# A change to a kernel

A Trainium2 kernel in raw Bass. Each change is traced through the code before it is run; then its result is given, and at the end why.

## The inputs

From the reference program:

~~~python
kernel_name = 'mk_recurrent_d2_jaxref_r8_3c6b36'
~~~

The reference program's inputs, by name, type and shape:

~~~text
L0_attn_x: float32 [4, 512, 256]
L0_attn_W_q: float32 [256, 256]
L0_attn_W_kv: float32 [256, 256]
L0_attn_W_o: float32 [256, 256]
L0_ffn_router_w: float32 [64, 256]
L0_ffn_w_gate: float32 [64, 256, 96]
L0_ffn_w_up: float32 [64, 256, 96]
L0_ffn_w_down: float32 [64, 96, 256]
L1_attn_norm_w: float32 [256]
L1_attn_wq: float32 [2048, 256]
L1_attn_wk: float32 [2048, 256]
L1_attn_wv: float32 [2048, 256]
L1_attn_wo: float32 [256, 2048]
L1_attn_qA: float32 [16, 256]
L1_attn_qB: float32 [2048, 16]
L1_attn_kA: float32 [16, 256]
L1_attn_kB: float32 [2048, 16]
L1_attn_vA: float32 [16, 256]
L1_attn_vB: float32 [2048, 16]
L1_attn_oA: float32 [16, 2048]
L1_attn_oB: float32 [256, 16]
L1_ffn_gate_w: float32 [16, 256]
L1_ffn_sgate_w: float32 [1, 256]
L1_ffn_w13: float32 [16, 352, 256]
L1_ffn_w2: float32 [16, 256, 176]
L1_ffn_shared_gate_up_w: float32 [1408, 256]
L1_ffn_shared_down_w: float32 [256, 704]
~~~

## The kernel

This version passes the check below. Parts that the changes do not touch are left out, as marked.

~~~python
from contextlib import ExitStack
import concourse.bass as bass
import numpy as np
from concourse import mybir
F32 = mybir.dt.float32
BF16 = mybir.dt.bfloat16
U32 = mybir.dt.uint32
I32 = mybir.dt.int32
ALU = mybir.AluOpType
ACT = mybir.ActivationFunctionType
AX = mybir.AxisListType
P = 128
T = 2048
NB, SEQ, D = 4, 512, 256
NT = T // P
TPB = SEQ // P
DC = D // P
# ... lines 18 to 21 left out
SLOTS = E0 * CAP
FULL = 8192
H1, DH, RANK, WIN = 16, 128, 16, 64
GH = 4
NG = H1 // GH
# ... lines 27 to 34 stand in the diff
def constants():
    s = np.arange(P)
    c = {}
    c["ident"] = np.eye(P)
    c["tri"] = (s[:, None] <= s[None, :])
    c["tri_strict"] = (s[:, None] < s[None, :])
    c["iota"] = np.tile(s[None, :], (P, 1))
    c["pid"] = s[:, None]
    c["tile_id"] = np.tile(np.arange(NT)[None, :], (P, 1))
    n = np.arange(HD0)
    f = np.zeros((HD0, HD0))
    f[:, 0] = 0.25
    f[:, 8] = 0.25 * (-1.0) ** n
    for k in range(1, 8):
        f[:, k] = np.sqrt(2 / HD0) * np.cos(2 * np.pi * k * n / HD0)
        f[:, 8 + k] = np.sqrt(2 / HD0) * np.sin(2 * np.pi * k * n / HD0)
    back = f / 4 / np.sqrt(2)
    back[:, 0], back[:, 8] = f[:, 0] / 4, f[:, 8] / 4
    c["fwd"] = np.kron(np.eye(H0), f)
    c["back"] = np.kron(np.eye(H0), back)
    theta = (1.0 / 10000.0 ** (np.arange(DH // 2, dtype=np.float32) / np.float32(DH // 2))).astype(np.float32)
    ang = (np.arange(SEQ, dtype=np.float32)[None, :] * theta[:, None]).astype(np.float64)
    c["cos"] = np.concatenate([np.cos(ang), np.cos(ang)], 0)
    c["sin"] = np.concatenate([-np.sin(ang), np.sin(ang)], 0)
    q, k = s[:, None], np.arange(KW)[None, :] - WIN
    seen = (k <= q) & (k >= q - WIN + 1)
    c["mask_first"] = np.where(seen & (k >= 0), 0.0, -1e30)
    c["mask"] = np.where(seen, 0.0, -1e30)
    return {name: np.ascontiguousarray(a, dtype=np.float32) for name, a in c.items()}
def build(nc, io, dbg):
    ctx = ExitStack()
    with ctx:
        def sb(name, shape, dt=F32):
            return ctx.enter_context(nc.sbuf_tensor(name, shape, dt))
        def sem(name):
            return ctx.enter_context(nc.semaphore(name))
        def dram(name, shape, dt=F32):
            return nc.dram_tensor(name, shape, dt, kind="ExternalOutput" if name in dbg else "Internal").ap()
        xn_d = dram("xn_d", (T, D))
        y0_d = dram("y0_d", (SLOTS, D))
        wqk_d = dram("wqk_d", (NG, P, 2, DC, 512))
        xn2_d = dram("xn2_d", (T, D))
        y1_d = dram("y1_d", (XSLOTS, D))
        hT_d = dram("hT_d", (NT, P, DC, P))
        xT_d = dram("xT_d", (NT, P, DC, P))
# ... lines 80 to 88 left out
        x_sb = sb("x_sb", [P, NT, D])
        s_sb = sb("s_sb", [P, NT, D])
# ... lines 91 to 107 left out
        w4 = sb("w4", [P, NT, K1])
        gate1 = sb("gate1", [P, NT])
# ... lines 110 to 112 left out
        arena = sb("arena", [P, ARENA])
# ... lines 114 to 116 left out
            def take(self, parts, *shape, dt=F32):
                n = int(np.prod(shape))
                words = n if dt in (F32, U32, I32) else (n + 1) // 2
                a = arena[0:parts, self.at:self.at + words]
                self.at += words
                assert self.at <= ARENA, self.at
                if dt is not F32:
                    a = a.bitcast(dt)
                if len(shape) == 2:
                    a = a.rearrange("p (a b) -> p a b", a=shape[0])
                if len(shape) == 3:
                    a = a.rearrange("p (a b c) -> p a b c", a=shape[0], b=shape[1])
                if len(shape) == 4:
                    a = a.rearrange("p (a b c d) -> p a b c d", a=shape[0], b=shape[1], c=shape[2])
                return a
        ps = [ctx.enter_context(nc.psum_tensor(f"ps{k}", [P, 512], F32)) for k in range(8)]
        turn = {e: sem(f"turn_{e}") for e in ("pe", "act", "dve", "pool", "sp")}
        stage = sem("stage")
        STAGES = [0]
        def rest(eng, name):
            eng.sem_inc(turn[name], 1)
# ... lines 138 to 140 left out
        CR = 2
        def done(eng, s, t, per=1, cr=CR):
            eng.wait_ge(s, (t + 1 + cr) * per)
        def free(eng, s, t, per=1, cr=CR):
            eng.wait_ge(s, (t + 1) * per)
        AHEAD = 4
        LORA_ORDER = (2, 0, 1)
        def upto(eng, s, k):
            eng.wait_ge(s, k + 1 + AHEAD)
        names = {}
        def loop_sem(name, by, per=1, cr=CR):
            s = sem(name)
            names.setdefault(by, []).append((s, per * cr))
            return s
        class Landed:
            def __init__(self, name, n=1, buffers=2):
                self.s = [loop_sem(f"{name}{u}", "sp", 16 * n, 1) for u in range(buffers)]
                self.n, self.buffers = n, buffers
            def done(self, eng, t, u):
                eng.wait_ge(self.s[u], 16 * self.n // self.buffers * (t - u) + 32 * self.n)
            def free(self, eng, t, u):
                eng.wait_ge(self.s[u], 16 * self.n // self.buffers * (t - u) + 16 * self.n)
        consts_in, w0_in, wvo_in, wqk_in, lora_in, w0_mm = (
            sem(n) for n in ("consts_in", "w0_in", "wvo_in", "wqk_in", "lora_in", "w0_mm"))
        lora_mm, lora_add, lora_scaled, wqk_out = (sem(n) for n in ("lora_mm", "lora_add", "lora_scaled", "wqk_out"))
        x_in = sem("x_in")
        var_ready, std_ready, stats_ready = sem("var_ready"), sem("std_ready"), sem("stats_ready")
# ... lines 168 to 176 left out
        nrm_sq = sem("nrm_sq")
        chosen0, counted0, exp0_in, exp0_done, table0_in, table0_mm = (
            sem(n) for n in ("chosen0", "counted0", "exp0_in", "exp0_done", "table0_in", "table0_mm"))
# ... lines 180 to 188 left out
        xg_in = [sem(f"xg_in{u}") for u in range(4)]
# ... lines 190 to 199 left out
        yg_in = [sem(f"yg_in{u}") for u in range(2)]
        zeroed = sem("zeroed")
# ... lines 202 to 205 left out
        ohhi_ready, tab_tiles = sem("ohhi_ready"), sem("tab_tiles")
        xn2_ready = loop_sem("xn2_ready", "act")
        xn2_kept = loop_sem("xn2_kept", "dve")
        xn2_out = Landed("xn2_out")
        tr5_ps = loop_sem("tr5_ps", "pe")
        tr5_rd = loop_sem("tr5_rd", "act")
        tr5_out = Landed("tr5_out", 2)
        lg5_ps = loop_sem("lg5_ps", "pe")
        lg5_rd = loop_sem("lg5_rd", "dve")
        chosen, counted, ranked, exp5_in, exp5_done, table_in, table_mm = (
            sem(n) for n in ("chosen", "counted", "ranked", "exp5_in", "exp5_done", "table_in", "table_mm"))
        tabs_in = sem("tabs_in")
        h_in = Landed("h_in", 2)
# ... lines 219 to 236 left out
        w13_in = sem("w13_in")
        ic7_ready = loop_sem("ic7_ready", "pool", 1, AHEAD)
        xs_in = [sem(f"xs_in{u}") for u in range(4)]
# ... lines 240 to 242 left out
        sg1_ready = loop_sem("sg1_ready", "act", 1, AHEAD)
        h1_ready = loop_sem("h1_ready", "dve", 1, AHEAD)
        h1T_ps = loop_sem("h1T_ps", "pe", 1, AHEAD)
        h1T_rd = loop_sem("h1T_rd", "act", 1, AHEAD)
        y1_ps = loop_sem("y1_ps", "pe", 1, AHEAD)
# ... lines 248 to 261 stand in the diff
        g1_ready = loop_sem("g1_ready", "act")
        fin_ready = loop_sem("fin_ready", "dve")
        out_done = Landed("out_done")
        NC0 = NT * K0
        R1 = Region()
# ... lines 267 to 295 left out
        R1.at = at_ohe
        tab_rhs = R1.take(P, NC0, 2 * PAIRS, dt=BF16)
        R1.at = at_prod
        ohlo = R1.take(P, NC0, P, dt=BF16)
        R1.at = at_prod
        assert R1.at <= at_ohhi
        R1.at = at_ohhi
        mk0 = R1.take(P, NT, E0, dt=BF16)
        R1.at = at_prod
        ohs = [R1.take(P, NT, K0 // 2, E0, dt=BF16), R1.take(P, NT, K0 // 4, E0, dt=BF16)]
        R1.at = at_s2
# ... lines 307 to 310 left out
        R1.at = at_ohe
# ... lines 312 to 332 left out
        R5.at = at_end_w
# ... lines 334 to 339 left out
        lg5 = R5.take(P, 2, E1 + 1)
        mx5 = R5.take(P, 2, 8)
        mi5 = R5.take(P, 2, 8, dt=U32)
        lgA = R5.take(P, NT, E1 + 1)
        mxA = R5.take(P, NT, K1)
        idA = R5.take(P, NT, K1)
        end_of_4 = R5.at
        R5.at = 0
        exA = R5.take(P, NT, E1)
        zA = R5.take(P, NT)
        sgA = R5.take(P, NT)
        ohA = R5.take(P, NT, K1, E1, dt=BF16)
        mkA = R5.take(P, NT, E1, dt=BF16)
        cnt = [R5.take(P, NT, E1) for _ in range(3)]
        rank = R5.take(P, NT, E1)
        ntl_i = R5.take(P, E1, dt=I32)
        ntl = [R5.take(P, E1) for _ in range(3)]
        prodA = R5.take(P, NT, K1, E1)
        dstA = R5.take(P, NT * K1)
        tileA = R5.take(P, NT * K1)
        dstI = R5.take(P, NT * K1, dt=I32)
        loA = R5.take(P, NT * K1, dt=I32)
        hiA = R5.take(P, NT * K1, dt=I32)
        ohhiA = R5.take(P, NT * K1, XT, dt=BF16)
        tab5 = R5.take(P, NT * K1, 2 * XT, dt=BF16)
        tab5f = R5.take(P, XT)
        etmp = R5.take(1, XT, E1)
        etf = R5.take(1, XT)
        assert R5.at <= at_end_w
        R5.at = at_end_w + 2 * K0
        ohloA = R5.take(P, NT * K1, P, dt=BF16)
        R6 = Region()
        qk_c = R6.take(P, 2, SEQ)
        qk_s = R6.take(P, 2, SEQ)
        qr = R6.take(P, 2, SEQ)
        kr = R6.take(P, 2, WIN + SEQ)
        vv = [R6.take(P, TPB, GH * DH) for _ in range(2)]
        sm = R6.take(P, TPB, KW)
        mn = R6.take(P, TPB)
        pp = [R6.take(P, TPB, 2 * P) for _ in range(2)]
        rs = R6.take(P, TPB)
# ... lines 381 to 387 stand in the diff
        mask1 = R6.take(P, KW)
# ... lines 389 to 397 stand in the diff
        y1s = wv_flat[:, 4 * D:8 * D].rearrange("p (u d) -> p u d", u=4)
        yr = wv_flat[:, 8 * D:16 * D].rearrange("p (u k d) -> p u k d", u=2, k=K1)
        xsT = wo_flat[:, 0:4 * D].rearrange("p (u c n) -> p u c n", u=4, c=DC)
        mix1 = wo_flat[:, 4 * D:6 * D].rearrange("p (u d) -> p u d", u=2)
# ... lines 402 to 408 stand in the diff
        h1 = sb("h1", [P, 2, F1])
        block = ctx.enter_context(nc.Block())
        NPAIR = NB * NG // 2
        def by_pairs(eng, body):
# ... lines 413 to 418 stand in the diff
                with eng.Fori(0, GT // 2) as i:
                    for u in range(2):
                        t = GT * g + 2 * i + u
                        if g < NT // GT:
# ... lines 423 to 429 left out
        def over_tiles(eng, body):
            body(0, 0, first=True)
            with eng.Fori(0, NT // 2 - 1) as i:
                body(2 * i + 1, 1)
                body(2 * i + 2, 0)
            body(NT - 1, 1, last=True)
        def flat(a):
            return a.rearrange("p a b -> p (a b)")
        def row(a):
            return a.rearrange("p a b -> p (a b)")
        def credit(eng, name):
            for s, n in names.get(name, []):
                eng.sem_inc(s, n)
        def pipelined(front, back, eng):
            front(0, 0)
            with eng.Fori(0, NT // 2 - 1) as i:
# ... lines 446 to 453 left out
        def _(sp):
            credit(sp, "sp")
            sp.dma_start(x_sb[:, :, :], io["x"].rearrange("(n p) d -> p n d", p=P)).then_inc(x_in, 16)
            for k, name in enumerate(("wq0", "wkv0", "wo0T")):
                sp.dma_start(w0_raw[:, k], io[name].rearrange("(c p) n -> p c n", p=P)).then_inc(w0_in, 16)
            sp.dma_start(fwd, io["fwd"].rearrange("(c p) n -> p c n", p=P)).then_inc(w0_in, 16)
            sp.dma_start(back, io["back"].rearrange("(c p) n -> p c n", p=P)).then_inc(w0_in, 16)
            for t, name in ((ident, "ident"), (tri, "tri"), (iota, "iota"), (pid, "pid"), (tile_id, "tile_id"), (norm_w, "norm_w")):
                sp.dma_start(t[:, :], io[name]).then_inc(consts_in, 16)
            sp.dma_start(rtT[:, :, :], io["rtT"].rearrange("(c p) n -> p c n", p=P)).then_inc(consts_in, 16)
            sp.dma_start(gtT[:, :, :], io["gtT"].rearrange("(c p) n -> p c n", p=P)).then_inc(consts_in, 16)
            sp.dma_start(wv_sb[:, :, :], io["wvT"].rearrange("(c p) n -> p c n", p=P)).then_inc(wvo_in, 16)
            sp.dma_start(wo_sb[:, :, :], io["woT"].rearrange("(h p) n -> p h n", p=P)).then_inc(wvo_in, 16)
# ... lines 467 to 475 left out
            def load_experts(j, u):
                upto(sp, y0_ps, j - 4)
                for g, name in ((0, "w_gate"), (1, "w_up")):
                    sp.dma_start(wgu_e[:, u, 4 * g:4 * g + 4, :],
                                 io[name][bass.ds(2 * j, 2)].rearrange("e (c p) f -> p (e c) f", p=P)).then_inc(we_in.s[u], 16)
                sp.dma_start(wd_e[:, u], io["w_down"][bass.ds(2 * j, 2)].rearrange("e f d -> f e d")).then_inc(we_in.s[u], 16)
# ... lines 482 to 487 left out
            with sp.Fori(0, PAIRS // 4 - 1) as i:
# ... lines 489 to 491 left out
            for k in range(4):
                if k == 0:
                    load_experts(PAIRS - 1, 3)
                    sp.dma_start(lora_oa, io["oA"]).then_inc(lora_in, 16)
                    sp.dma_start(lora_ob, io["oBT"]).then_inc(lora_in, 16)
                    for j, (an, bn) in ((2, ("vA", "vBT")), (0, ("qA", "qBT")), (1, ("kA", "kBT"))):
                        sp.dma_start(lora_a[:, j], io[an]).then_inc(lora_in, 16)
                        sp.dma_start(lora_b[:, j], io[bn]).then_inc(lora_in, 16)
                    for j, wn in enumerate(("wqT", "wkT")):
                        sp.dma_start(wqk_raw[:, j], io[wn].rearrange("(c p) n -> p c n", p=P)).then_inc(wqk_in, 16)
                store_outputs(PAIRS - 4 + k, k)
            for u in range(4):
                y0_out.done(sp, PAIRS - 4 + u, u)
            stage_end(sp, 3)
            for dst, name in ((cos, "cos"), (sin, "sin"), (mask0, "mask_first"), (mask1, "mask")):
                sp.dma_start(dst, io[name]).then_inc(tabs_in, 16)
            with sp.Fori(0, NT // 2) as i:
                for u in range(2):
                    t = 2 * i + u
                    done(sp, xn2_ready, t)
                    sp.dma_start(xn2_d[bass.ds(t * P, P), :], xn2[:, u]).then_inc(xn2_out.s[u], 16)
                    done(sp, tr5_rd, t)
                    sp.dma_start(hT_d[bass.ds(t, 1)].rearrange("a p c n -> p (a c) n"), tr5[:, u, 0]).then_inc(tr5_out.s[u], 16)
                    sp.dma_start(xT_d[bass.ds(t, 1)].rearrange("a p c n -> p (a c) n"), tr5[:, u, 1]).then_inc(tr5_out.s[u], 16)
            for u in range(2):
                xn2_out.done(sp, NT - 2 + u, u)
                tr5_out.done(sp, NT - 2 + u, u)
            def load_group(n, g, b, gg):
                sp.dma_start(wqk[gg], wqk_d[bass.ds(g, 1)].rearrange("a p s c n -> p (a s) c n")).then_inc(h_in.s[gg], 16)
                sp.dma_start(hT[gg], hT_d[bass.ds(b * TPB, TPB)].rearrange("n p c t -> p n c t")).then_inc(h_in.s[gg], 16)
            sp.wait_ge(wqk_out, 16 * 8)
# ... lines 523 to 528 stand in the diff
                    load_group(2 * i + gg, 2 * (i % 2) + gg, i // 2, gg)
            stage_end(sp, 5)
# ... lines 531 to 541 stand in the diff
                    upto(sp, y1_rd, j)
                    sp.dma_start(y1_d[bass.ds(j * P, P), :], y1s[:, u]).then_inc(y1_out.s[u], 16)
            for u in range(4):
                y1_out.done(sp, XT - 4 + u, u)
            sp.sem_inc(y1_kept, 1)
# ... lines 547 to 560 stand in the diff
        def _(pe):
            credit(pe, "pe")
            pe.wait_ge(consts_in, 16 * 8)
            pe.wait_ge(w0_in, 80)
            for m in range(DC):
# ... lines 566 to 574 left out
            def front(t, u):
                done(pe, xn_ready, t)
                free(pe, xnT_rd, t)
# ... lines 578 to 580 left out
            def back_(t, u):
                done(pe, xnT_rd, t)
                free(pe, lg_rd, t)
                for c in range(DC):
                    pe.matmul(ps[4 + u][:, 0:E0], xnT[:, u, c], rtT[:, c, :], start=(c == 0), stop=(c == DC - 1))
                free(pe, qkv_rd, t)
# ... lines 587 to 591 left out
            def running_sum(b, tt):
                t = TPB * b + tt
# ... lines 594 to 596 left out
                for j in range(tt):
                    pe.matmul(out, ones[:, :], row(qkv[:, bass.ds(TPB * b + j, 1), D:2 * D]), start=(j == 0), stop=False)
                pe.matmul(out, tri[:, :], row(qkv[:, bass.ds(t, 1), D:2 * D]), start=(tt == 0), stop=True).then_inc(cum_ps, 1)
            def spectral(b, last_batch):
                for tt in range(TPB):
                    t, u = TPB * b + tt, tt % 2
# ... lines 603 to 704 left out
            pe.matmul(ps[5][:, 0:NT * E1], ones_bf[:, :], flat(mkA), start=True, stop=True).then_inc(counted, 1)
# ... lines 706 to 745 left out
            def attend(h, n, gg, hh):
# ... lines 747 to 749 left out
                for q in range(TPB):
# ... lines 751 to 759 left out
            def output(n, g, gg, valued):
                upto(pe, ot_rd, n * GH + GH - 1)
                upto(pe, v_rd, (n + valued) * TPB + TPB - 1)
# ... lines 763 to 770 left out
            h_in.done(pe, 0, 0)
            project(0, 0, 0)
            for q in range(TPB):
                values(0, 0, 0, q)
            project(1, 0, 1)
            upto(pe, v_rd, TPB - 1)
            scores(0, 0)
            def pair(i, last_pair):
                for k in range(2 * GH):
# ... lines 780 to 787 left out
                    elif not last_pair:
                        values(n + 1, 2 * ((i + 1) % 2), 0, hh)
                    attend(h, n, gg, hh)
                    if hh == GH - 1:
# ... lines 792 to 797 stand in the diff
            def rows_in(i, j, u):
                pe.wait_ge(xs_in[u], 16 * (i + 1))
                upto(pe, xsT_rd, j - 2)
                for c in range(DC):
                    last = pe.transpose(ps[u % 2][:, c * P:(c + 1) * P], xs[:, u, c * P:(c + 1) * P], ident[:, :])
                last.then_inc(xsT_ps, 1)
            def up_proj(e, lhs, bank):
                for c in range(DC):
                    last = pe.matmul(ps[bank][:, 0:2 * F1], lhs[:, c], w13[:, c, bass.ds(e, 1), :].rearrange("p a f -> p (a f)"),
                                     start=(c == 0), stop=(c == DC - 1))
                return last
            def turn_h(u):
                pe.transpose(ps[4 + u][:, 0:P], h1[:, u, 0:P], ident[:, :])
                return pe.transpose(ps[4 + u][0:F1 - P, P:2 * P], h1[:, u, P:F1], ident[:, :])
            def down_proj(e, u, bank, start, stop):
                pe.matmul(ps[bank][:, 0:D], h1T[:, u, 0:P], w2a[:, bass.ds(e, 1), :].rearrange("p a d -> p (a d)"),
                          start=start, stop=False)
                return pe.matmul(ps[bank][:, 0:D], h1T[0:F1 - P, u, P:2 * P],
                                 w2b[:, bass.ds(e, 1), :].rearrange("p a d -> p (a d)"), start=False, stop=stop)
            def routed_up(e, j, u):
                upto(pe, xsT_rd, j)
                upto(pe, h1_ready, j - 2)
                up_proj(e, xsT[:, u], 2 + u % 2).then_inc(gu1_ps, 1)
            def routed(i, k, last_tiles):
# ... lines 822 to 826 left out
                upto(pe, h1_ready, j)
                upto(pe, h1T_rd, j - 2)
                turn_h(k % 2).then_inc(h1T_ps, 1)
                if not (last_tiles and k == 3):
                    routed_up(e, j + 1, (k + 1) % 4)
                e = expert_of(j)
                upto(pe, h1T_rd, j)
                upto(pe, y1_rd, j - 2)
                down_proj(e, k % 2, 6 + k % 2, True, True).then_inc(y1_ps, 1)
# ... lines 836 to 875 stand in the diff
            act.wait_ge(var_ready, 1)
            nc.scalar.activation(tmpa, var, ACT.Sqrt).then_inc(std_ready, 1)
            stage_end(act, 0)
            def normed(t, u):
                free(act, xnT_ps, t)
                xn_stored.free(act, t, u)
                nc.scalar.activation(xn[:, u], row(x_sb[:, bass.ds(t, 1), :]), ACT.Identity,
                                     bias=nmr[:, bass.ds(t, 1)], scale=rstd[:, bass.ds(t, 1)]).then_inc(xn_ready, 1)
            def turned(t, u):
                done(act, xnT_ps, t)
                free(act, qkv_ps, t)
                nc.scalar.activation(flat(xnT[:, u]), ps[u][:, 0:D], ACT.Copy).then_inc(xnT_rd, 1)
            def qkv_out(t, u):
                done(act, qkv_ps, t)
                nc.scalar.activation(row(qkv[:, bass.ds(t, 1), :]), ps[2 + u][:, :], ACT.Copy).then_inc(qkv_rd, 1)
# ... lines 891 to 894 left out
            with act.Fori(0, NT // 2 - 2) as i:
# ... lines 896 to 906 left out
            done(act, ss_ready, NT - 1)
# ... lines 908 to 913 left out
            def spectral(b, last_batch):
                for tt in range(TPB):
                    t, u = TPB * b + tt, tt % 2
# ... lines 917 to 922 left out
                    nc.scalar.activation(row(s_sb[:, bass.ds(t, 1), :]), ps[4 + u][:, 0:D], ACT.Copy).then_inc(s0_rd, 1)
# ... lines 924 to 938 left out
            def gate_out(j, u):
                upto(act, gu_ps, j)
                upto(act, hm_ready, j - 4)
                nc.scalar.activation(sg0[:, u], ps[2 + u % 2][0:F0, 0:P], ACT.Silu).then_inc(sg_ready, 1)
# ... lines 943 to 962 left out
            def finish(t, u):
                done(act, mix_done, t)
                nc.scalar.activation(mix[:, u], mix[:, u], ACT.Silu).then_inc(g_ready, 1)
# ... lines 966 to 983 left out
            def follow(t, u):
# ... lines 985 to 992 left out
                tr5_out.free(act, t, u)
                free(act, lg5_ps, t)
# ... lines 995 to 998 left out
            nc.scalar.activation(flat(w4[:, :, :]), flat(w4[:, :, :]), ACT.Exp)
            nc.scalar.activation(sgA, lgA[:, :, E1], ACT.Exp, scale=-1.0)
# ... lines 1001 to 1009 left out
            def value_out(n, gg, q):
                upto(act, v_ps, n * TPB + q)
                nc.scalar.activation(vv[gg][:, q], ps[2][:, :], ACT.Copy).then_inc(v_rd, 1)
            def exponentials(h, u):
# ... lines 1014 to 1016 left out
                for q in range(TPB):
# ... lines 1018 to 1021 left out
            for q in range(TPB):
# ... lines 1023 to 1030 left out
                    if not (last_pair and k == 2 * GH - 1):
                        exponentials(h + 1, (k + 1) % 2)
                    if not (last_pair and gg):
                        value_out(n + 1, 1 - gg, hh)
            by_pairs(act, pair)
# ... lines 1036 to 1041 stand in the diff
                nc.scalar.activation(flat(xsT[:, u]), ps[u % 2][:, 0:D], ACT.Copy).then_inc(xsT_rd, 1)
            def gate_out(s_in, s_free, s_out, j, u):
                upto(act, s_in, j)
                upto(act, s_free, j - 2)
                nc.scalar.activation(sg1[:, u], ps[2 + u][:, 0:F1], ACT.Silu).then_inc(s_out, 1)
            def h_out(s_in, s_free, s_out, j, u):
                upto(act, s_in, j)
                upto(act, s_free, j - 2)
                nc.scalar.activation(h1T[:, u, 0:P], ps[4 + u][:, 0:P], ACT.Copy)
                nc.scalar.activation(h1T[0:F1 - P, u, P:2 * P], ps[4 + u][0:F1 - P, P:2 * P], ACT.Copy)
                act.drain().then_inc(s_out, 1)
            def routed(i, k, last_tiles):
# ... lines 1054 to 1056 left out
                h_out(h1T_ps, y1_ps, h1T_rd, j, k % 2)
                if not (last_tiles and k == 3):
                    gate_out(gu1_ps, h1_ready, sg1_ready, j + 1, (k + 1) % 2)
            rows_out(0, 0)
            rows_out(1, 1)
            gate_out(gu1_ps, h1_ready, sg1_ready, 0, 0)
            with act.Fori(0, XT // 4 - 1) as i:
                for k in range(4):
# ... lines 1065 to 1091 stand in the diff
            credit(dve, "dve")
            nc.vector.memset(ones[:, :], 1.0)
            nc.vector.memset(ones_bf[:, :], 1.0)
            dve.wait_ge(w0_mm, 1)
            for m in range(DC):
# ... lines 1097 to 1102 left out
            def statistics(at, times):
                dve.drain()
                nc.vector.tensor_tensor(tmpa[:, at], stat6[:, at, 1], stat6[:, at, 4], ALU.subtract)
                nc.vector.tensor_tensor(nmr[:, at], stat6[:, at, 1], stat6[:, at, 4], ALU.add)
                nc.vector.tensor_tensor(var[:, at], stat6[:, at, 2], stat6[:, at, 5], ALU.add)
                dve.drain()
                nc.vector.tensor_tensor(tmpa[:, at], tmpa[:, at], tmpa[:, at], ALU.mult)
                nc.vector.tensor_scalar(var[:, at], var[:, at], 1.0 / D, LN_EPS, ALU.mult, ALU.add)
                dve.drain()
                nc.vector.scalar_tensor_tensor(var[:, at], tmpa[:, at], 0.25, var[:, at], ALU.mult, ALU.add).then_inc(var_ready, 1)
# ... lines 1113 to 1115 left out
                nc.vector.scalar_tensor_tensor(nmr[:, at], nmr[:, at], -0.5, rstd[:, at], ALU.mult, ALU.mult)
            with dve.Fori(0, NT) as t:
                nc.vector.bn_stats(row(stat6[:, bass.ds(t, 1), :]), row(x_sb[:, bass.ds(t, 1), :]))
            statistics(slice(0, NT), 1)
            stage_end(dve, 0)
            def front(t, u):
                done(dve, qkv_ps, t)
# ... lines 1123 to 1125 left out
                nc.vector.tensor_copy(row(lgA0[:, bass.ds(t, 1), :]), lg[:, u])
                dve.drain()
                nc.vector.max_index(mi[:, u], mx[:, u], lg[:, u])
                nc.vector.tensor_copy(row(mxA0[:, bass.ds(t, 1), :]), mx[:, u])
                dve.drain()
                nc.vector.tensor_copy(idA0[:, bass.ds(t * K0, K0)], mi[:, u])
            def back_(t, u):
                done(dve, sq_ready, t)
                nc.vector.tensor_reduce(row(ss[:, bass.ds(t, 1), :]), sq[:, u].rearrange("p (g d) -> p g d", d=HD0), AX.X, ALU.add)\
# ... lines 1135 to 1201 left out
            def h_product(j, u):
                upto(dve, sg_ready, j)
                upto(dve, y0_ps, j - 4)
                nc.vector.tensor_tensor(hm0[:, u], ps[2 + u % 2][0:F0, P:2 * P], sg0[:, u], ALU.mult).then_inc(hm_ready, 1)
# ... lines 1206 to 1229 left out
            def finish(t, u):
# ... lines 1231 to 1235 left out
                nc.vector.bn_stats(row(stat6[:, bass.ds(t, 1), :]), row(x_sb[:, bass.ds(t, 1), :])).then_inc(x1_done, 1)
            def between(g):
# ... lines 1238 to 1253 left out
                for n in range(8 * g, 8 * g + 8):
# ... lines 1255 to 1260 left out
                    nc.vector.scalar_tensor_tensor(a, ps[4 + n % 4][:, :], 1.0 / RANK, a, ALU.mult, ALU.add).then_inc(lora_add, 1)
            def follow(t, u):
                done(dve, xn2_ready, t)
                nc.vector.tensor_copy(row(s_sb[:, bass.ds(t, 1), :]), xn2[:, u]).then_inc(xn2_kept, 1)
                done(dve, lg5_ps, t)
                nc.vector.tensor_copy(lg5[:, u], ps[2 + u][:, 0:E1 + 1]).then_inc(lg5_rd, 1)
# ... lines 1267 to 1335 left out
            nc.vector.tensor_tensor(ohhiA, iota_bf[:, 0:XT].unsqueeze(1).to_broadcast([P, NT * K1, XT]),
                                    hiA.unsqueeze(2).to_broadcast([P, NT * K1, XT]), ALU.is_equal).then_inc(ohhi_ready, 1)
# ... lines 1338 to 1359 left out
            def cosine(h, s):
                upto(dve, proj_mm, 2 * h + s)
                upto(dve, rope_done, 2 * h + s - 2)
                nc.vector.tensor_tensor(qk_c[:, s], ps[s][:, :], cos, ALU.mult).then_inc(cos_rd, 1)
            def turned(h, u, s):
# ... lines 1365 to 1367 left out
                nc.vector.tensor_tensor(dst, qk_c[:, s], qk_s[:, s], ALU.add).then_inc(rope_done, 1)
            def masked(h):
# ... lines 1370 to 1372 left out
                for q in range(TPB):
                    mask = mask0 if q == 0 else mask1
                    nc.vector.tensor_tensor_reduce(out=sm[:, q], in0=ps[3 + q // 2][:, (q % 2) * KW:(q % 2 + 1) * KW], in1=mask,
                                                   scale=-SCALE, scalar=3e38, op0=ALU.add, op1=ALU.min,
# ... lines 1377 to 1394 left out
            def pair(i, last_pair):
                for k in range(2 * GH):
# ... lines 1397 to 1412 left out
                    if hh == GH - 1:
                        for half in range(2):
                            upto(dve, op_ps, 2 * n + half)
                            a = s_sb[:, bass.ds(i // 2 * TPB + 2 * half, 2), :]
                            nc.vector.tensor_tensor(a, ps[2 if half == 0 else 7][:, :].rearrange("p (a d) -> p a d", a=2), a, ALU.add)\
                                .then_inc(op_rd, 1)
# ... lines 1419 to 1424 stand in the diff
                nc.vector.tensor_tensor(h1[:, u], sg1[:, u], ps[2 + u][:, F1:2 * F1], ALU.mult).then_inc(s_out, 1)
            def routed(i, k, last_tiles):
                j = 4 * i + k
                if not (last_tiles and k == 3):
                    product(sg1_ready, h1T_ps, h1_ready, j + 1, (k + 1) % 2)
                upto(dve, y1_ps, j)
                y1_out.free(dve, j, k)
                nc.vector.tensor_copy(y1s[:, k], ps[6 + k % 2][:, 0:D]).then_inc(y1_rd, 1)
            product(sg1_ready, h1T_ps, h1_ready, 0, 0)
            with dve.Fori(0, XT // 4 - 1) as i:
                for k in range(4):
# ... lines 1436 to 1480 stand in the diff
            stage_end(pool, 0)
            with pool.Fori(0, NT // 2) as i:
                for u in range(2):
                    t = 2 * i + u
                    done(pool, qkv_rd, t)
                    free(pool, ss_ready, t)
                    a = row(qkv[:, bass.ds(t, 1), :])
                    rest(pool, "pool")
                    nc.gpsimd.tensor_tensor(sq[:, u], a, a, ALU.mult).then_inc(sq_ready, 1)
            stage_end(pool, 1)
            def normalise(t, u):
                a = row(qkv[:, bass.ds(t, 1), :]).rearrange("p (h k) -> p h k", k=HD0)
                nc.gpsimd.tensor_tensor(a, a, row(ss[:, bass.ds(t, 1), :]).unsqueeze(2).to_broadcast([P, 2 * H0, HD0]), ALU.mult)\
                    .then_inc(qkn_ready, 1)
            def products(t, u):
# ... lines 1496 to 1499 left out
                q = row(qkv[:, bass.ds(t, 1), 0:D])
                q4, c4, a4, b4, y4 = v4(q), v4(cs[:, u]), v4(pa), v4(pb), v4(yy[:, u])
                nc.gpsimd.tensor_tensor(pa, q, cs[:, u], ALU.mult)
                nc.gpsimd.tensor_tensor(b4[:, :, 0], q4[:, :, 1], c4[:, :, 0], ALU.mult)
                nc.gpsimd.tensor_tensor(b4[:, :, 1], q4[:, :, 0], c4[:, :, 1], ALU.mult)
                pool.drain()
                nc.gpsimd.tensor_tensor(y4[:, :, 0], a4[:, :, 0], a4[:, :, 1], ALU.subtract)
                nc.gpsimd.tensor_tensor(y4[:, :, 1], b4[:, :, 0], b4[:, :, 1], ALU.add)
# ... lines 1508 to 1512 left out
            with pool.Fori(0, NT // 2 - 1) as i:
# ... lines 1514 to 1519 left out
            with pool.Fori(0, PAIRS // 4) as i:
# ... lines 1521 to 1530 left out
            with pool.Fori(0, NT // 2) as i:
                for u in range(2):
# ... lines 1533 to 1535 left out
                    nc.gpsimd.tensor_copy(ic4[:, u * K0:(u + 1) * K0].rearrange("p a b -> p (a b)"),
                                          row(dest[:, bass.ds(t, 1), :])).then_inc(ic4_ready, 1)
# ... lines 1538 to 1547 left out
            def sine(h):
                for s in range(2):
                    upto(pool, swap_rd, 2 * h + s)
                    rest(pool, "pool")
                    nc.gpsimd.tensor_tensor(qk_s[:, s], qk_s[:, s], sin, ALU.mult).then_inc(sin_done, 1)
            def normalized(h, u):
# ... lines 1554 to 1556 left out
                nc.gpsimd.tensor_tensor(a, a, ri.unsqueeze(2).to_broadcast([P, TPB, KW]), ALU.mult).then_inc(pn_done, 1)
# ... lines 1558 to 1569 left out
            with pool.Fori(0, XT // 4) as i:
# ... lines 1571 to 1579 left out
            with pool.Fori(0, NT // 2) as i:
                for u in range(2):
                    t = 2 * i + u
                    free(pool, sum_done, t)
                    rest(pool, "pool")
                    nc.gpsimd.tensor_copy(ic8[:, u], row(dest1[:, bass.ds(t, 1), :])).then_inc(ic8_ready, 1)
                    done(pool, ic8_ready, t)
                    rest(pool, "pool")
                    for k in range(K1):
                        pool.indirect_dma_start(yr[:, u, k], None, y1_d, bass.IndirectOffsetOnAxis(ap=ic8[:, u, k:k + 1], axis=0)).then_inc(yr_in[u], 16)
DEBUG = ()
def kernel(**inputs):
# ... lines 1592 to 1602 stand in the diff
        "rtT": a["L0_ffn_router_w"].T, "w_gate": a["L0_ffn_w_gate"], "w_up": a["L0_ffn_w_up"], "w_down": a["L0_ffn_w_down"],
        "norm_w": a["L1_attn_norm_w"].reshape(DC, P).T,
        "wqT": a["L1_attn_wq"].T, "wkT": a["L1_attn_wk"].T, "wvT": a["L1_attn_wv"].T, "woT": a["L1_attn_wo"].T,
# ... lines 1606 to 1612 stand in the diff
    nc = bacc.Bacc("TRN2", target_bir_lowering=False, num_devices=1)
    io = {k: nc.dram_tensor(f"in_{k}", v.shape, F32, kind="ExternalInput").ap() for k, v in laid.items()}
    io["out"] = nc.dram_tensor("out", (T, D), F32, kind="ExternalOutput").ap()
    build(nc, io, DEBUG)
    r = run_bass_kernel_spmd(nc, [{f"in_{k}": v for k, v in laid.items()}], core_ids=[0])
    return r.results[0]["out"].reshape(NB, SEQ, D)
~~~

## The check

Each version is built for the chip and then run in the instruction-level simulator with its race detector on. The run must end, and the outputs must be finite and agree with the reference within bounds. A version can fail by a data race, a semaphore race, a deadlock, NaN or inf, wrong values, a read of memory that it has not written, or a refusal by the build. The simulator fills memory that was never written with NaN and refuses most reads of bytes that still belong to an earlier tile.

## Change 1, to the kernel above

~~~diff
--- before.py
+++ after.py
@@ -27,8 +27,7 @@
 SCALE = DH ** -0.5
 RMS_EPS = 1e-6
 E1, K1, F1, FS = 16, 4, 176, 704
-NS = FS // F1
-EA = E1 + NS
+FC = -(-FS // P)
 XT = T * K1 // P + E1
 XSLOTS = XT * P
 KW = P + WIN
@@ -248,14 +247,14 @@
         y1_rd = loop_sem("y1_rd", "dve", 1, AHEAD)
         y1_out = Landed("y1_out", 1, 4)
         y1_kept = sem("y1_kept")
-        xT_in = Landed("xT_in", 1, 4)
-        xT_used = loop_sem("xT_used", "pe", 1, AHEAD)
+        shared_in = sem("shared_in")
+        xb_in = [sem(f"xb_in{u}") for u in range(2)]
+        xb_used = loop_sem("xb_used", "pe", 1, AHEAD)
         gus_ps = loop_sem("gus_ps", "pe", 1, AHEAD)
         sgs_ready = loop_sem("sgs_ready", "act", 1, AHEAD)
         hs_ready = loop_sem("hs_ready", "dve", 1, AHEAD)
-        hsT_ps = loop_sem("hsT_ps", "pe", 1, AHEAD)
-        hsT_rd = loop_sem("hsT_rd", "act", 1, AHEAD)
         ys_ps = loop_sem("ys_ps", "pe", 1, AHEAD)
+        ys_rd = loop_sem("ys_rd", "dve", 1, AHEAD)
         ic8_ready = loop_sem("ic8_ready", "pool")
         yr_in = [sem(f"yr_in{u}") for u in range(2)]
         sum_done = loop_sem("sum_done", "dve")
@@ -381,7 +380,9 @@
         ri = R6.take(P, TPB)
         pT = R6.take(P, 2, 2 * KW)
         oT = [R6.take(P, GH, SEQ) for _ in range(2)]
+        R6_gap = R6.at
         R6.at = max(R6.at, end_of_4)
+        R6_tail = R6.at
         cos = R6.take(P, SEQ)
         sin = R6.take(P, SEQ)
         mask0 = R6.take(P, KW)
@@ -389,9 +390,17 @@
         wqk = [R6.take(P, 2, DC, 512) for _ in range(2)]
         hT = [R6.take(P, TPB, DC, P) for _ in range(2)]
         R7 = Region()
-        w13 = R7.take(P, DC, EA, 2 * F1)
-        w2a = R7.take(P, EA, D)
-        w2b = R7.take(F1 - P, EA, D)
+        w13 = R7.take(P, DC, E1, 2 * F1)
+        w2a = R7.take(P, E1, D)
+        R7.at = max(R7.at, R6_gap)
+        sgw = R7.take(P, DC, 2 * FS)
+        sdw = R7.take(P, FC, D)
+        xb = R7.take(P, 2, TPB, DC, P)
+        assert R7.at <= R6_tail
+        hsT = R7.take(P, FC, SEQ)
+        w2b = R7.take(F1 - P, E1, D)
+        sgs = R7.take(P, 2, SEQ)
+        sh0 = R7.take(P, TPB, D)
         wv_flat = wv_sb[:, :, :].rearrange("p c n -> p (c n)")
         wo_flat = wo_sb[:, :, :].rearrange("p h n -> p (h n)")
         xs = wv_flat[:, 0:4 * D].rearrange("p (u d) -> p u d", u=4)
@@ -402,7 +411,6 @@
         h1T = wo_flat[:, 8 * D:10 * D].rearrange("p (u n) -> p u n", u=2)
         g1 = wo_flat[:, 10 * D:12 * D].rearrange("p (u d) -> p u d", u=2)
         fin = wo_flat[:, 6 * D:8 * D].rearrange("p (u d) -> p u d", u=2)
-        xT = wo_flat[:, 12 * D:16 * D].rearrange("p (u c n) -> p u c n", u=4, c=DC)
         ic7 = sb("ic7", [P, 4], U32)
         ic8 = sb("ic8", [P, 2, K1], U32)
         sg1 = sb("sg1", [P, 2, F1])
@@ -413,6 +421,7 @@
             with eng.Fori(0, NPAIR - 1) as i:
                 body(i, False)
             body(NPAIR - 1, True)
+        RESULT_AFTER = ((None, None, 0, 1), (1, 2, 3, 4))
         GT = 4
         def by_groups(eng, begin, finish, between, follow):
             for g in range(NT // GT + 1):
@@ -523,6 +532,13 @@
             for gg in range(2):
                 load_group(gg, gg, 0, gg)
             stage_end(sp, 4)
+            def load_batch(b):
+                sp.dma_start(xb[:, b % 2], xT_d[b * TPB:(b + 1) * TPB].rearrange("n p c t -> p n c t")).then_inc(xb_in[b % 2], 16)
+            load_batch(0)
+            load_batch(1)
+            sp.dma_start(sgw, io["sguT"].rearrange("(c p) f -> p c f", p=P)).then_inc(shared_in, 16)
+            sp.dma_start(sdw[:, 0:FC - 1], io["sdT"][0:(FC - 1) * P, :].rearrange("(c p) d -> p c d", p=P)).then_inc(shared_in, 16)
+            sp.dma_start(sdw[0:FS - (FC - 1) * P, FC - 1], io["sdT"][(FC - 1) * P:FS, :]).then_inc(shared_in, 16)
             with sp.Fori(1, NPAIR) as i:
                 for gg in range(2):
                     upto(sp, proj_mm, 2 * GH * (2 * i + gg - 1) - 1)
@@ -531,11 +547,8 @@
             sp.dma_start(w13, io["w13T"].rearrange("(c p) e f -> p c e f", p=P)).then_inc(w13_in, 16)
             sp.dma_start(w2a, io["w2T"][:, 0:P, :].rearrange("e f d -> f e d")).then_inc(w13_in, 16)
             sp.dma_start(w2b, io["w2T"][:, P:F1, :].rearrange("e f d -> f e d")).then_inc(w13_in, 16)
-            def load_xT(t, u):
-                upto(sp, xT_used, t - 4)
-                sp.dma_start(xT[:, u], xT_d[bass.ds(t, 1)].rearrange("a p c n -> p (a c) n")).then_inc(xT_in.s[u], 16)
-            for t in range(3):
-                load_xT(t, t)
+            upto(sp, xb_used, 0)
+            load_batch(2)
             with sp.Fori(0, XT // 4) as i:
                 for u in range(4):
                     j = 4 * i + u
@@ -547,14 +560,11 @@
             def store_out(t, u):
                 done(sp, fin_ready, t)
                 sp.dma_start(io["out"][bass.ds(t * P, P), :], fin[:, u]).then_inc(out_done.s[u], 16)
-            with sp.Fori(0, NT // 4 - 1) as i:
-                for k in range(4):
-                    load_xT(4 * i + k + 3, (k + 3) % 4)
-                    store_out(4 * i + k, k % 2)
-            for k in range(4):
-                if k == 0:
-                    load_xT(NT - 1, 3)
-                store_out(NT - 4 + k, k % 2)
+            upto(sp, xb_used, 1)
+            load_batch(3)
+            with sp.Fori(0, NT // 2) as i:
+                for u in range(2):
+                    store_out(2 * i + u, u)
             for u in range(2):
                 out_done.done(sp, NT - 2 + u, u)
         @block.tensor
@@ -792,6 +802,34 @@
                         output(n, 2 * (i % 2) + gg, gg, 0 if last_pair and gg else 1)
             by_pairs(pe, pair)
             stage_end(pe, 5)
+            def shared_up(b, c):
+                n, rows = FC * b + c, min(P, FS - c * P)
+                upto(pe, hs_ready, n - 2)
+                for g in range(2):
+                    for d in range(DC):
+                        last = pe.matmul(ps[2 * (c % 2) + g][0:rows, :], sgw[:, d, g * FS + c * P:g * FS + c * P + rows],
+                                         xb[:, bass.ds(b % 2, 1), :, d, :].rearrange("p a n t -> p (a n) t"),
+                                         start=(d == 0), stop=(d == DC - 1))
+                last.then_inc(gus_ps, 1)
+            def shared_down(b, k, after_routed):
+                t = TPB * b + k
+                upto(pe, hs_ready, FC * b + FC - 1)
+                upto(pe, ys_rd, t - TPB)
+                if after_routed:
+                    upto(pe, y1_rd, XT - 1)
+                for c in range(FC):
+                    rows = min(P, FS - c * P)
+                    last = pe.matmul(ps[4 + k][:, 0:D], hsT[0:rows, c, k * P:(k + 1) * P], sdw[0:rows, c], start=(c == 0), stop=(c == FC - 1))
+                last.then_inc(ys_ps, 1)
+            def shared(b, after_routed):
+                for c in range(FC):
+                    shared_up(b, c)
+                pe.sem_inc(xb_used, 1)
+                for k in range(TPB):
+                    shared_down(b, k, after_routed)
+            pe.wait_ge(shared_in, 48)
+            pe.wait_ge(xb_in[0], 16)
+            shared(0, False)
             pe.wait_ge(w13_in, 48)
             def expert_of(j):
                 return pe.value_load(etab[0:1, bass.ds(j, 1)], min_val=0, max_val=E1 - 1)
@@ -836,40 +874,15 @@
             rows_in(0, 0, 0)
             rows_in(0, 1, 1)
             routed_up(expert_of(0), 0, 0)
+            upto(pe, ys_rd, TPB - 1)
             with pe.Fori(0, XT // 4 - 1) as i:
                 for k in range(4):
                     routed(i, k, False)
             for k in range(4):
                 routed(XT // 4 - 1, k, True)
-            def shared_up(t, q, u):
-                n = NS * t + q
-                if q == 0:
-                    xT_in.done(pe, t, u)
-                upto(pe, hs_ready, n - 4)
-                up_proj(E1 + q, xT[:, u], q).then_inc(gus_ps, 1)
-            def shared(t, u, last_tile):
-                for q in range(NS):
-                    n = NS * t + q
-                    upto(pe, hs_ready, n)
-                    upto(pe, hsT_rd, n - 2)
-                    turn_h(q % 2).then_inc(hsT_ps, 1)
-                    if q == NS - 1:
-                        pe.sem_inc(xT_used, 1)
-                    if not (last_tile and q >= NS - 2):
-                        shared_up(t + (q + 2) // NS, (q + 2) % NS, (u + (q + 2) // NS) % 4)
-                    if q == 0:
-                        free(pe, sum_done, t)
-                    upto(pe, hsT_rd, n)
-                    down_proj(E1 + q, q % 2, 6 + u % 2, q == 0, q == NS - 1).then_inc(ys_ps, 1)
-            upto(pe, h1T_rd, XT - 1)
-            shared_up(0, 0, 0)
-            shared_up(0, 1, 0)
-            upto(pe, y1_rd, XT - 1)
-            with pe.Fori(0, NT // 4 - 1) as i:
-                for k in range(4):
-                    shared(4 * i + k, k, False)
-            for k in range(4):
-                shared(NT - 4 + k, k, k == 3)
+            for b in range(1, NB):
+                pe.wait_ge(xb_in[b % 2], 16 * (b // 2 + 1))
+                shared(b, True)
         @block.scalar
         def _(act):
             credit(act, "act")
@@ -1036,6 +1049,13 @@
             stage_end(act, 5)
             def evacuate(dst, src):
                 nc.scalar.activation(dst, src, ACT.Copy)
+            def shared_gate(b, c):
+                n, rows = FC * b + c, min(P, FS - c * P)
+                upto(act, gus_ps, n)
+                upto(act, hs_ready, n - 2)
+                nc.scalar.activation(sgs[0:rows, c % 2], ps[2 * (c % 2)][0:rows, :], ACT.Silu).then_inc(sgs_ready, 1)
+            for c in range(FC):
+                shared_gate(0, c)
             def rows_out(j, u):
                 upto(act, xsT_ps, j)
                 upto(act, gu1_ps, j - 4)
@@ -1065,27 +1085,19 @@
                     routed(i, k, False)
             for k in range(4):
                 routed(XT // 4 - 1, k, True)
-            def shared_gate(n, q):
-                upto(act, gus_ps, n)
-                upto(act, hs_ready, n - 2)
-                nc.scalar.activation(sg1[:, q % 2], ps[q][:, 0:F1], ACT.Silu).then_inc(sgs_ready, 1)
             def out_gate(t, u):
                 done(act, sum_done, t)
                 free(act, fin_ready, t)
                 nc.scalar.activation(g1[:, u], mix1[:, u], ACT.Silu).then_inc(g1_ready, 1)
-            def shared(t, u, first=False, last=False):
-                for q in range(NS):
-                    n = NS * t + q
-                    h_out(hsT_ps, ys_ps, hsT_rd, n, q % 2)
-                    if not (last and q >= NS - 2):
-                        shared_gate(n + 2, (q + 2) % NS)
-                    if q == 2 and not first:
-                        out_gate(t - 1, 1 - u)
-            upto(act, h1_ready, XT - 1)
-            shared_gate(0, 0)
-            shared_gate(1, 1)
-            upto(act, y1_ps, XT - 1)
-            over_tiles(act, shared)
+            for b in range(1, NB):
+                for c in range(FC):
+                    shared_gate(b, c)
+                    for k in range(TPB):
+                        if c == RESULT_AFTER[b == 1][k]:
+                            out_gate(TPB * (b - 1) + k, k % 2)
+                out_gate(TPB * b, 0)
+                out_gate(TPB * b + 1, 1)
+            out_gate(NT - 2, 0)
             out_gate(NT - 1, 1)
         @block.vector
         def _(dve):
@@ -1419,6 +1431,16 @@
                             dve.drain()
             by_pairs(dve, pair)
             stage_end(dve, 5)
+            def shared_product(b, c):
+                n, rows = FC * b + c, min(P, FS - c * P)
+                upto(dve, sgs_ready, n)
+                upto(dve, ys_ps, TPB * b - 1)
+                nc.vector.tensor_tensor(hsT[0:rows, c], sgs[0:rows, c % 2], ps[2 * (c % 2) + 1][0:rows, :], ALU.mult).then_inc(hs_ready, 1)
+            for c in range(FC):
+                shared_product(0, c)
+            for k in range(TPB):
+                upto(dve, ys_ps, k)
+                nc.vector.tensor_copy(sh0[:, k], ps[4 + k][:, 0:D]).then_inc(ys_rd, 1)
             def product(s_in, s_free, s_out, j, u):
                 upto(dve, s_in, j)
                 upto(dve, s_free, j - 2)
@@ -1436,45 +1458,45 @@
                     routed(i, k, False)
             for k in range(4):
                 routed(XT // 4 - 1, k, True)
-            def shared_product(n, q):
-                upto(dve, sgs_ready, n)
-                upto(dve, hsT_ps, n - 2)
-                nc.vector.tensor_tensor(h1[:, q % 2], sg1[:, q % 2], ps[q][:, F1:2 * F1], ALU.mult).then_inc(hs_ready, 1)
-            def add_routed(t, u, k):
+            def sum_up(t, k):
+                u = k % 2
+                dve.wait_ge(yr_in[u], 16 * K1 // 2 * (t - u) + 16 * K1)
+                free(dve, g1_ready, t)
+                if t < TPB:
+                    nc.vector.tensor_scalar(mix1[:, u], sh0[:, k], gate1[:, t:t + 1], None, ALU.mult)
+                else:
+                    upto(dve, ys_ps, t)
+                    nc.vector.tensor_scalar(mix1[:, u], ps[4 + k][:, 0:D], gate1[:, t:t + 1], None, ALU.mult).then_inc(ys_rd, 1)
+                for j in range(K1):
+                    dve.drain()
+                    last = nc.vector.scalar_tensor_tensor(mix1[:, u], yr[:, u, j], w4[:, t, j:j + 1], mix1[:, u], ALU.mult, ALU.add)
+                last.then_inc(sum_done, 1)
+            def result(t, k):
+                u = k % 2
+                done(dve, g1_ready, t)
+                out_done.free(dve, t, u)
+                nc.vector.tensor_tensor(g1[:, u], g1[:, u], s_sb[:, t], ALU.mult)
                 dve.drain()
-                return nc.vector.scalar_tensor_tensor(mix1[:, u], yr[:, u, k],
-                                                      w4[:, bass.ds(t, 1), k:k + 1].rearrange("p a b -> p (a b)"), mix1[:, u],
-                                                      ALU.mult, ALU.add)
-            def sum_up(t, u, part):
-                if part == 0:
-                    upto(dve, ys_ps, NS * t + NS - 1)
-                    dve.wait_ge(yr_in[u], 16 * K1 // 2 * (t - u) + 16 * K1)
-                    free(dve, g1_ready, t)
-                    nc.vector.tensor_scalar(mix1[:, u], ps[6 + u][:, 0:D], gate1[:, bass.ds(t, 1)], None, ALU.mult)
-                    add_routed(t, u, 0)
-                elif part == 1:
-                    add_routed(t, u, 1)
-                    add_routed(t, u, 2)
-                elif part == 2:
-                    add_routed(t, u, 3).then_inc(sum_done, 1)
-                else:
-                    done(dve, g1_ready, t)
-                    out_done.free(dve, t, u)
-                    nc.vector.tensor_tensor(g1[:, u], g1[:, u], row(s_sb[:, bass.ds(t, 1), :]), ALU.mult)
-                    dve.drain()
-                    nc.vector.tensor_tensor(fin[:, u], row(x_sb[:, bass.ds(t, 1), :]), g1[:, u], ALU.add).then_inc(fin_ready, 1)
-            def shared(t, u, first=False, last=False):
-                for q in range(NS):
-                    if not (last and q >= NS - 2):
-                        shared_product(NS * t + q + 2, (q + 2) % NS)
-                    if not first:
-                        sum_up(t - 1, 1 - u, q)
-            upto(dve, h1T_ps, XT - 1)
-            shared_product(0, 0)
-            shared_product(1, 1)
-            over_tiles(dve, shared)
-            for part in range(4):
-                sum_up(NT - 1, 1, part)
+                nc.vector.tensor_tensor(fin[:, u], x_sb[:, t], g1[:, u], ALU.add).then_inc(fin_ready, 1)
+            for b in range(1, NB):
+                t0 = TPB * (b - 1)
+                for c in range(FC):
+                    shared_product(b, c)
+                    for k in range(TPB):
+                        if c == RESULT_AFTER[b == 1][k]:
+                            if t0 + k:
+                                result(t0 + k - 1, (k - 1) % TPB)
+                            sum_up(t0 + k, k)
+                    if c == RESULT_AFTER[b == 1][TPB - 1] + (1 if b > 1 else 0):
+                        result(t0 + TPB - 1, TPB - 1)
+                sum_up(TPB * b, 0)
+                result(TPB * b, 0)
+                sum_up(TPB * b + 1, 1)
+            result(NT - 3, 1)
+            sum_up(NT - 2, 2)
+            sum_up(NT - 1, 3)
+            result(NT - 2, 2)
+            result(NT - 1, 3)
         @block.gpsimd
         def _(pool):
             credit(pool, "pool")
@@ -1592,11 +1614,6 @@
     import concourse.bacc as bacc
     from concourse.bass_utils import run_bass_kernel_spmd
     a = {k: np.ascontiguousarray(v) for k, v in inputs.items()}
-    E, I2, I = E1, 2 * F1, F1
-    gu = a["L1_ffn_shared_gate_up_w"]
-    shared = gu.reshape(2, NS, F1, D).transpose(1, 0, 2, 3).reshape(NS, 2 * F1, D)
-    w13 = np.concatenate([a["L1_ffn_w13"], shared], 0)
-    w2 = np.concatenate([a["L1_ffn_w2"].transpose(0, 2, 1), a["L1_ffn_shared_down_w"].T.reshape(NS, F1, D)], 0)
     laid = {
         "x": a["L0_attn_x"].reshape(T, D),
         "wq0": a["L0_attn_W_q"], "wkv0": a["L0_attn_W_kv"], "wo0T": a["L0_attn_W_o"].T,
@@ -1606,7 +1623,8 @@
         "qA": a["L1_attn_qA"], "kA": a["L1_attn_kA"], "vA": a["L1_attn_vA"], "oA": a["L1_attn_oA"],
         "qBT": a["L1_attn_qB"].T, "kBT": a["L1_attn_kB"].T, "vBT": a["L1_attn_vB"].T, "oBT": a["L1_attn_oB"].T,
         "gtT": np.concatenate([a["L1_ffn_gate_w"], a["L1_ffn_sgate_w"]], 0).T,
-        "w13T": w13.transpose(2, 0, 1), "w2T": w2,
+        "w13T": a["L1_ffn_w13"].transpose(2, 0, 1), "w2T": a["L1_ffn_w2"].transpose(0, 2, 1),
+        "sguT": a["L1_ffn_shared_gate_up_w"].T, "sdT": a["L1_ffn_shared_down_w"].T,
     }
     laid.update(constants())
     laid = {k: np.ascontiguousarray(v) for k, v in laid.items()}
~~~

### Trace

1. Hunks in diff order.
- Constants: `NS`, `EA` go; `FC = -(-704 // 128)` = 6, last chunk 704-640 = 64 rows.
- Semaphores: `shared_in`, `xb_in[2]`, `xb_used` (pe), `ys_rd` (dve) arrive; `xT_in`, `xT_used`, `hsT_ps`, `hsT_rd` go.
- Arena: `R6_gap`, `R6_tail`; R7 gains `sgw`, `sdw`, `xb`, `hsT`, `sgs`, `sh0`; `w13`, `w2a`, `w2b` shrink to 16 experts; in `wo_flat`, `xT` goes.
- `RESULT_AFTER` table.
- SP: `load_batch`, shared weights loaded after stage 4, batches 2 and 3 behind `xb_used`, `store_out` loop re-rolled.
- PE: `shared_up` on banks 0-3, `shared_down` on banks 4-7, `shared(0)` before routing and 1-3 after.
- ACT: `shared_gate`, `out_gate` interleaved.
- DVE: `shared_product`, `sh0` copies, `sum_up`, `result`.
- Host: `w13T`, `w2T`, `sguT`, `sdT`.

2. Do the early loads hit memory stage 5 uses? R6 up to the gap, in words: 1024+1024+1024+1152+4096+768+4+2048+4+4+768+4096 = 16012. `w13` is 2·16·352 = 11264, plus `w2a` 4096 = 15360, so R7 moves to 16012. `sgw` 2816, `sdw` 1536, `xb` 2048 end at 22412, and `assert R7.at <= R6_tail` keeps them below `cos`. They are issued after `stage_end(sp, 4)`. `hsT`, `w2b`, `sgs`, `sh0` can overlie the R6 tail, but each is written after its engine's stage 5 end. R7 ends at 31628 words. `ARENA` and `end_of_4` rest on unprinted lines, so neither assertion can be evaluated here.

3. Are the weights laid out right? `sguT` is (256, 1408), gate columns 0-703, up from 704; `g * FS + c * P` picks them. `sdT` is (704, 256); chunk 5 loads 64 rows and `shared_down` reads `sdw[0:rows]` and `hsT[0:rows]` with rows = 64. No unwritten row is read. `shared_in` reaches 48 by three DMAs and the wait asks for all 48.

4. Banks in `shared_up`: c=0 uses 0 and 1, c=1 uses 2 and 3, c=2 returns to 0 and 1 after `upto(pe, hs_ready, n - 2)`. FC is even, so n and c agree in parity across batches. The product reads the up bank and follows `sgs_ready`, so `hs_ready` closes ACT's read too. The product has one PSUM operand, which VectorE permits.

5. Handover to routing: `shared_down` waits for `hs_ready` 5, so banks 0-3 are free for `rows_in` and `routed_up`; `upto(pe, ys_rd, TPB - 1)` frees 4-7 for `turn_h` and `down_proj`. Return: routing's last trip waits for `h1_ready` 63+ and `h1T_rd`, and `after_routed` adds `upto(pe, y1_rd, XT - 1)`. Each bank has its closing wait.

6. DVE order by hand. b=1: c=1 `sum_up(0)`; c=2 `result(0)`, `sum_up(1)`; c=3 `result(1)`, `sum_up(2)`; c=4 `result(2)`, `sum_up(3)`, `result(3)`; then `sum_up(4)`, `result(4)`, `sum_up(5)`. b=2: c=0 `result(5)`, `sum_up(6)`; c=1 `result(6)`, `sum_up(7)`; c=2 `result(7)`; then 8 and 9. b=3 likewise reaches `sum_up(13)`; the tail gives `result(13)`, sums 14 and 15, results 14 and 15. Every t occurs once, ascending, with k = t % 4. ACT gates 0-3, 4, 5, then 6, 7, 8, 9, and so on to 15: the same order.

7. Is there a cycle? `sum_up(6)` needs `g1_ready` of 4, gated at the end of ACT's b=1. `shared_down` t=10 needs `ys_rd` 6, supplied by DVE at b=2, c=0, whose own wait is only on earlier gates. `result(2)` needs store 0 landed; SP first waits for `xb_used` 1, which PE posts after `hs_ready` 9, produced at DVE c=3, before `result(2)` at c=4. No cycle appears.

8. `sh0` is written by DVE and read much later by DVE. PE waits for `ys_rd` 3 before `routed`, and DVE then waits on `y1_ps`; that chain orders the read. `hsT` reuse waits for `ys_ps` 4b-1. `mix1`, `g1`, `fin` keep their `g1_ready`, `fin_ready` and `out_done` waits, with `drain` between dependent DVE ops.

9. Who frees `xb`? `load_batch(2)` overwrites `xb[:, 0]` after `upto(sp, xb_used, 0)`, a count of 5: four credits plus one. The increment is:
`for c in range(FC): shared_up(b, c)` then `pe.sem_inc(xb_used, 1)`.
Does it follow the completion of the reads? `shared_up(0, 5)` waited for `hs_ready` 3 only, proving chunks 0-3. Chunks 4 and 5 then have up to eight 512-column fp32 matmuls issued and unproved. Their `gus_ps` goes to ACT, not to PE. PE's own proof, `upto(pe, hs_ready, FC * b + FC - 1)`, stands in `shared_down`, after the increment.

10. Can a bare `sem_inc` stand for completion? The Trainium skill's PSUM page says a sequencer-only instruction waits only for earlier ones to be dispatched, and that the increment must sit on the producing instruction or on a drain. There is neither here. The removed code posted `xT_used` after `upto(pe, hs_ready, n)` for the tile's last q, which proved that tile's reads; that wait is what went missing.

11. Does another path order the DMA? Before `load_batch(2)`, SP has only issued `w13`, `w2a` and `w2b` loads, with no wait on them, on `hs_ready` or on `gus_ps`. So the write of `xb[:, 0]` is unordered with the moving reads of chunks 4 and 5, `xb[:, bass.ds(b % 2, 1), :, d, :]`. The same holds for `load_batch(3)` into `xb[:, 1]` after `xb_used` 1: the intervening stage stores prove only routed work. `xb_in` counts 32 for b=2 and 3 are themselves correct.

12. Weighing: bank schedule, counts and layouts close. The open place is `xb`, met first at batch 2's load, and it is unordered on every schedule whether or not bytes actually change. The remaining doubt is whether the simulator treats a PE `sem_inc` as following its matmuls; the printed lines do not settle that. The forecast is a data race on `xb` between the SP load and PE's matmul reads.

Verdict before the run: it fails with a data race (chance of passing: 37 in 100).

### Result

The version failed with a data race.

~~~text
RaceCondition: Single-core race (core 0)
WRITE(arena) without proper synchronization with prior op READ(arena) which is PE instruction #2765, but this WRITE is only synchronized with PE instructions through #2758. The current op is SDMA packets on HWDGE queue of SP (qSPDynamicHW) engines 0,1,2,3,4,5,6,7,8,9,10,11,12,13,14,15 (#262 on engine 0).
Prior Instruction I-2428 :  PE Matmult out=[dt.float32@ps3_set:[[512, 64], [1, 512]]] in=[dt.float32@arena_set+20364:[[32512, 128], [256, 4], [1, 128]], dt.float32@arena_set+17356:[[32512, 128], [1, 64]]] start_tensor_calc=True stop_tensor_calc=False tile_size=(128, 64) tile_position=(0, 0) 
Current Instruction I-384 :  SP DMACopy wait:S[xb_used]>=5 out=[dt.float32@arena_set+20364:[[32512, 128], [256, 4], [1, 256]]] in=[dt.float32@xT_d_set+262144:[[256, 128], [32768, 4], [1, 256]]] queue=qSPDynamicHW mode=Copy oob_is_err=True cce_op=AluOpType.bypass single_packet=False ant_dge_precooked=True  update:S[xb_in0]+=16
~~~

## Trying a fix

Step 9 found this fault. Arena offset 20364 is `xb[:, 0]`; weight offset 17356 is 16012 + 704 + 640, the up half of chunk 5, d = 0, into `ps3`. The DMA's `xb_used` >= 5 proves PE only through #2758. `gus_ps`, attached to each chunk's last matmul, proves these reads.

~~~diff
--- before.py
+++ after.py
@@ -250,5 +250,4 @@
         shared_in = sem("shared_in")
         xb_in = [sem(f"xb_in{u}") for u in range(2)]
-        xb_used = loop_sem("xb_used", "pe", 1, AHEAD)
         gus_ps = loop_sem("gus_ps", "pe", 1, AHEAD)
         sgs_ready = loop_sem("sgs_ready", "act", 1, AHEAD)
@@ -548,5 +547,5 @@
             sp.dma_start(w2a, io["w2T"][:, 0:P, :].rearrange("e f d -> f e d")).then_inc(w13_in, 16)
             sp.dma_start(w2b, io["w2T"][:, P:F1, :].rearrange("e f d -> f e d")).then_inc(w13_in, 16)
-            upto(sp, xb_used, 0)
+            upto(sp, gus_ps, FC - 1)
             load_batch(2)
             with sp.Fori(0, XT // 4) as i:
@@ -561,5 +560,5 @@
                 done(sp, fin_ready, t)
                 sp.dma_start(io["out"][bass.ds(t * P, P), :], fin[:, u]).then_inc(out_done.s[u], 16)
-            upto(sp, xb_used, 1)
+            upto(sp, gus_ps, 2 * FC - 1)
             load_batch(3)
             with sp.Fori(0, NT // 2) as i:
@@ -825,5 +824,4 @@
                 for c in range(FC):
                     shared_up(b, c)
-                pe.sem_inc(xb_used, 1)
                 for k in range(TPB):
                     shared_down(b, k, after_routed)
~~~

Counts 10 and 16 on `gus_ps` include the four credits and the last chunk of batch 0 or 1, so every read of that `xb` half has completed. Moving the old increment behind `shared_down` would deadlock: `hs_ready` 11 follows `result(2)`, which needs store 0 behind `load_batch(3)`. Here chunk 11 needs only `hs_ready` 9, produced before `result(2)`. Later PE increments follow the counted ones. A fault hidden in the untested second half remains the main risk. Chance of passing: 80 in 100.

The patched version passed the check.

The run ended with outputs in bounds, so the race is gone; the patched version was not run on a chip. The patch cures the fault: both reloads now wait on increments attached to the matmuls that read last. It gives up only the semaphore `xb_used`; early loads, bank schedule and interleaving stay. The deadlock that the forecast expects from a later `pe.sem_inc` was traced, not run.

## Why change 1 failed

The deciding rule comes from the Trainium skill's PSUM page: a sequencer-only increment follows the dispatch of earlier engine instructions, not their completion, so a release belongs on the last reading instruction or a later engine instruction of its queue, on a drain after it, or behind a wait or an explicit drain that proves it complete. Before the change, PE's wait on `hs_ready` for the tile's last chunk stood in front of `pe.sem_inc(xT_used, 1)` and protected the buffer. A chip would be exposed too.

The trace in hindsight. Steps 9 to 11 decided it: the bare increment, the last proven chunk and the unordered load.

Imprecise: step 5, "routing's last trip waits for `h1_ready` 63+". `XT` is 2048·4/128 + 16 = 80, so the last trip waits for tiles 76 to 79. False: step 7, "whose own wait is only on earlier gates". `sum_up(6)` also waits on `yr_in` and on `ys_ps` 6, and `result(5)`, queued just before it, waits for store 3.

The arena doubt of step 2 is settled: the build passed both assertions. The doubt of step 12 is settled as well: the checker does not take a PE `sem_inc` as following its matmuls. The batch 3 case of step 11 was not reached in the failing run; its increment had the same gap, and the patch covers it. Step 7's finding of no cycle could not be tested there, since the race stopped the run first; the patched version, whose second release still needs only `hs_ready` 9, ran to its end.

To carry over. When a buffer's release is posted by a bare `sem_inc` on an engine's queue, check that an earlier wait or explicit drain on that queue, or one of the consumer's own waits, proves the last instructions reading the buffer complete; otherwise wait on an increment attached to the last of them, to a later engine instruction of that queue, or to a drain after them. Before a release is moved later, retrace the waits of the queue that consumes it for a cycle.
